# A change to a kernel

A Trainium2 kernel in raw Bass. Each change is traced through the code before it is run; then its result is given, and at the end why.

## The inputs

From the reference program:

~~~python
kernel_name = 'mk_sandwich_d1_jaxref_r8_e312d3'
~~~

The reference program's inputs, by name, type and shape:

~~~text
L0_attn_x: float32 [16, 256, 128]
L0_attn_W_qkv: float32 [128, 384]
L0_attn_b_qkv: float32 [384]
L0_attn_W_out: float32 [128, 128]
L0_attn_b_out: float32 [128]
L0_ffn_Wfc_s: float32 [128, 512]
L0_ffn_bfc_s: float32 [512]
L0_ffn_Wproj_s: float32 [512, 128]
L0_ffn_bproj_s: float32 [128]
L0_ffn_Wr: float32 [128, 8]
L0_ffn_Wfc: float32 [8, 128, 512]
L0_ffn_bfc: float32 [8, 512]
L0_ffn_Wproj: float32 [8, 512, 128]
L0_ffn_bproj: float32 [8, 128]
~~~

## The kernel

This version passes the check below. Parts that the changes do not touch are left out, as marked.

~~~python
from contextlib import ExitStack
import concourse.bass as bass
from concourse import mybir
F32 = mybir.dt.float32
F32R = mybir.dt.float32r
BF16 = mybir.dt.bfloat16
I32 = mybir.dt.int32
U32 = mybir.dt.uint32
ALU = mybir.AluOpType
ACT = mybir.ActivationFunctionType
AX = mybir.AxisListType
D = 128
L = 256
NB = 16
N = NB * L
NBLK = N // 128
NS = NB // 2
NE = 8
HC = 4
TS = 256
ES = N + TS
NT = (2 * N + NE * (TS - 1)) // TS
XR = 130
EW = 512 + 4 + 128 + 512
PADBITS = 1.0
NFT = 4
FSTEP = {3: 0, 5: 1, 7: 2, 9: 3, 11: 4, 13: 5, 14: 6, 15: 7}
# ... lines 28 to 30 left out
W_QKV, W_OUT, W_R, W_1, W_B1, W_2, W_B2 = 0, 384, 512, 520, 1032, 1036, 1548
W_N = W_B2 + 128
# ... lines 33 to 35 left out
    def need(self, kind, i, per=1):
        v = (i + 1) * per
        if i >= 0 and self.seen.get(kind, 0) < v:
            self.e.wait_ge(self.sems[kind], v)
            self.seen[kind] = v
    def done(self, ins, kind, by=1):
        ins.then_inc(self.sems[kind], by)
# ... lines 43 to 46 left out
def build(nc, ctx, x, cst, tok, wpk, brow, epk, out):
    def sb(name, shape, dt=F32):
        return ctx.enter_context(nc.sbuf_tensor(name, shape, dt))
# ... lines 50 to 58 left out
    WP = sb("WP", [128, W_N])
    EP = sb("EP", [128, NE * EW])
# ... lines 61 to 73 left out
    RS = [sb(f"RS{i}", [128, 2]) for i in range(2)]
    NM = [sb(f"NM{i}", [128, 2]) for i in range(2)]
# ... lines 76 to 101 left out
    XS = [sb(f"XS{i}", [128, 4, 2, XR]) for i in range(3)]
    XA = sb("XA", [128, NB, 256])
# ... lines 104 to 106 left out
    LG = [sb(f"LG{i}", [128, 4, 8]) for i in range(2)]
# ... lines 108 to 125 left out
    TCM = sb("TCM", [128, NT, 8])
    TCW = sb("TCW", [128, NT, 8])
    TE = sb("TE", [128, NT])
    TSU = sb("TSU", [128, NT])
    TJ = sb("TJ", [128, NT])
    TR = sb("TR", [128, NT])
    TP_ = sb("TP_", [128, 8])
    TRI = sb("TRI", [128, NT], I32)
    TWI = sb("TWI", [128, NT], I32)
    TPI = sb("TPI", [128, 8], I32)
# ... lines 136 to 142 stand in the diff
    YG += [t[:, :, :, :].rearrange("p b c d -> p (b c d)")[:, 0:1024] for t in XS[0:2]]
    YG = [t.rearrange("p (b c d) -> p b c d", b=4, c=2) for t in YG]
    ST4 = [sb(f"ST4{i}", [128, 4, 6]) for i in range(2)]
    MV4 = [sb(f"MV4{i}", [128, 4, 2]) for i in range(2)]
    VE4 = [sb(f"VE4{i}", [128, 4]) for i in range(2)]
# ... lines 148 to 151 left out
    P = [ctx.enter_context(nc.psum_tensor(f"P{i}", [128, 512], F32)) for i in range(8)]
# ... lines 153 to 161 left out
    sem("st1", "ag1", "ve1", "r1", "nm1", "xn", "xt", "xT", "qk", "vp", "rl", "E", "V", "F", "KV")
    sem("kc", "cu", "s0", "qt", "qT", "sbm", "in", "dm", "dr", "de", "rc", "pm", "nr", "n1", "a")
    sem("at", "aT", "o", "sq", "ve2", "r2", "x1", "st3", "ag3", "ve3", "r3", "nm3", "xs", "x2t", "hi", "lg")
    sem("f1", "g", "f2", "sh")
    sem("lgc", "mx", "mi", "dg", "ge", "g1a", "g1", "g2", "if", "mk", "ms", "mc", "rk", "rb", "pd", "sl", "si", "aux", "sc0", "sc1", "sc2")
    sem("ne", "t1", "t2", "tc", "tle", "tcc", "tcm", "tcw", "te", "tsu", "tj", "tr", "tl", "dpad")
    sem(*[f"xg{i}" for i in range(NX)], "w1h", "w1l", "bt", "bxt", "bhi", "blo", "b1", "bg", "b2", "yb", "ys")
# ... lines 169 to 178 left out
    with nc.Block() as block:
        @block.sync
        def _(e):
# ... lines 182 to 188 left out
            for i in range(NE):
                e.dma_start(EP[:, i * EW:(i + 1) * EW], epk[:, i, :]).then_inc(sems[f"dep{i}"], 16)
# ... lines 191 to 194 left out
            for i in range(NE):
                r = e.value_load(TPI[0:1, i:i + 1], min_val=0, max_val=NE * ES - TS)
                e.dma_start(xd[bass.ds(r, TS), :].rearrange("(j p) c -> p j c", p=128), PAD[:, :, :])\
# ... lines 198 to 201 left out
            for t in range(NT):
# ... lines 203 to 208 left out
                e.dma_start(XG[k][:, :, :], xd[bass.ds(r, TS), :].rearrange("(j p) c -> p j c", p=128))\
                    .then_inc(sems[f"xg{k}"], 16)
            for i in range(3):
                q.need(f"sy{i}", (NT - 1 - i) // 3, 32)
# ... lines 213 to 220 left out
        def _(e):
            q = Eng(e, sems)
            e.dma_start(BR[:, :], brow).then_inc(sems["dbr"], 16)
            e.dma_start(WP[:, 0:512], wpk[:, 0:512]).then_inc(sems["dwp"], 16)
            e.dma_start(WP[:, 512:W_N], wpk[:, 512:W_N]).then_inc(sems["dwf"], 16)
            e.dma_start(TOK[:, :], tok).then_inc(sems["dtok"], 16)
            def xn(i):
                q.need("nm1", i)
                q.need("xt", i - 2)
                for j in range(2):
                    m = e.activation(XN[i % 2][:, j, :], X[:, 2 * i + j, :], ACT.Identity,
                                     bias=NM[i % 2][:, j:j + 1], scale=RS[i % 2][:, j:j + 1])
                q.done(m, "xn")
            def xT(i):
                q.need("xt", i)
# ... lines 236 to 249 stand in the diff
                q.done(e.activation(V[i % 2][:, :, :], P[2][:, 0:256].rearrange("p (j n) -> p j n", j=2), ACT.Copy),
                       "V")
            def qT(i):
                q.need("qt", i)
                q.need("in", i - 1)
                q.done(e.activation(QT[:, :], P[0][:, 0:128], ACT.Copy), "qT")
            def aT(i):
                q.need("at", i)
                q.need("o", i - 2)
                q.done(e.activation(AT[i % 2][:, :, :], P[0][:, 0:256].rearrange("p (j t) -> p j t", j=2), ACT.Copy),
                       "aT")
            def sq(i):
                q.need("o", i)
                q.need("ve2", i - 2)
                for j in range(2):
                    if i or j:
                        q.need("sq", 2 * i + j - 1)
                    q.done(e.activation(SQ[:, :], P[6][:, j * 128:(j + 1) * 128], ACT.Square,
                                        accum_out=SS[i % 2][:, j:j + 1]), "sq")
            def xs(i):
                s = i // 2
                q.need("nm3", i)
                if s >= 3:
                    q.need(f"sc{s % 3}", s // 3 - 1, 128)
                for j in range(2):
                    m = e.activation(XS[s % 3][:, (2 * i + j) % 4, :, 0:128],
                                     X[:, 2 * i + j, :].unsqueeze(1).broadcast_to([128, 2, 128]), ACT.Identity,
                                     bias=NM3[i % 2][:, j:j + 1], scale=R3[i % 2][:, j:j + 1])
# ... lines 278 to 284 stand in the diff
                q.done(e.activation(GE[s % 2][:, :], DG[s % 2][:, :], ACT.Exp), "ge")
            def gelu(i, half, bank):
                q.need("f2", i - 2)
                for c in (2 * half, 2 * half + 1):
                    q.need("f1", 4 * i + c | 1)
                    q.done(e.activation(H[i % 2][:, c, :], P[bank][:, (c % 2) * 256:(c % 2) * 256 + 256],
                                        ACT.Gelu_apprx_tanh, bias=WP[:, W_B1 + c:W_B1 + c + 1]), "g")
            def sh(i, bank):
                q.need("f2", i)
                q.done(e.activation(SH[:, 2 * i:2 * i + 2, :], P[bank][:, 0:256].rearrange("p (j n) -> p j n", j=2),
                                    ACT.Copy), "sh")
            def rtile_hi(t):
# ... lines 297 to 300 left out
                q.done(e.activation(XH[t % 3][:, :], P[5 * (t % 2)][:, 0:256], ACT.Copy), "bhi")
            def rtile_gelu(t):
                q.need("b2", t - 2)
                if t < 2:
                    q.need("f2", NB - NFT - 1)
                q.need("bt", t)
                for c in range(HC):
# ... lines 308 to 314 stand in the diff
                    q.need(f"sy{t % 3}", t // 3 - 1, 32)
                for j in range(2):
# ... lines 317 to 344 stand in the diff
                sh(i, 2)
            rtile_hi(0)
            rtile_hi(1)
            rtile_gelu(0)
            for t in range(NT):
                if t + 2 < NT:
                    rtile_hi(t + 2)
                if t + 1 < NT:
                    rtile_gelu(t + 1)
                rtile_ys(t)
            def zn(g):
                q.need("nm4", g)
                q.need("ou", g - 2)
                for j in range(4):
                    m = e.activation(ZN[g % 2][:, j, :], SH[:, 4 * g + j, :], ACT.Identity,
                                     bias=NM4[g % 2][:, j:j + 1], scale=R4[g % 2][:, j:j + 1])
                q.done(m, "zn")
            gelu(NB - NFT, 0, 1)
            gelu(NB - NFT, 1, 2)
            g = 0
            for i in range(NB - NFT, NB):
                if i + 1 < NB:
                    b = 1 + 2 * ((i + 1 - NB + NFT) % 2)
                    gelu(i + 1, 0, b)
                    gelu(i + 1, 1, b + 1)
                sh(i, 6 + (i % 2))
# ... lines 371 to 376 left out
        def _(e):
# ... lines 378 to 384 left out
            def setup():
# ... lines 386 to 392 left out
                cw(e.tensor_scalar(WP[:, W_QKV:W_QKV + 128], WP[:, W_QKV:W_QKV + 128], s, None, ALU.mult), False)
                cw(e.tensor_scalar(BR[:, 0:128], BR[:, 0:128], s, None, ALU.mult))
                cw(e.tensor_scalar(BR[:, 0:256], BR[:, 0:256], 1e-4, None, ALU.add))
                cw(e.tensor_reduce(WM[:, 0:1], WP[:, W_OUT:W_OUT + 128], AX.X, ALU.add))
                cw(e.tensor_scalar(WM[:, 1:2], WM[:, 0:1], 1.0 / 128, None, ALU.mult))
                cw(e.tensor_scalar(WP[:, W_OUT:W_OUT + 128], WP[:, W_OUT:W_OUT + 128], WM[:, 1:2], None,
                                   ALU.subtract), False)
                cw(e.tensor_reduce(BM[:, 0:1], BR[:, 384:512], AX.X, ALU.add))
# ... lines 401 to 404 left out
                cw(e.scalar_tensor_tensor(BRR[:, :], BR[:, :], CS[0:2, C_UW:C_UW + 1], BT[:, :], ALU.mult, ALU.add),
# ... lines 406 to 411 left out
            def st1(i):
                q.need(f"dx{XOF[i]}", 0, 16)
                for j in range(2):
                    m = e.bn_stats(ST[i % 2][:, j, :], X[:, 2 * i + j, :])
                q.done(m, "st1")
            def ag1(i):
                q.need("st1", i)
                q.need("nm1", i - 2)
                for j in range(2):
                    m = e.bn_aggr(MV[i % 2][:, j, :], ST[i % 2][:, j, :])
                q.done(m, "ag1")
            def ve1(i):
                q.need("ag1", i)
                q.need("r1", i - 2)
                q.done(e.tensor_scalar(VE[i % 2][:, :], MV[i % 2][:, :, 1], 1e-5, None, ALU.add), "ve1")
            def nm1(i):
                q.need("r1", i)
                q.need("xn", i - 2)
                q.done(e.scalar_tensor_tensor(NM[i % 2][:, :], MV[i % 2][:, :, 0], -1.0, RS[i % 2][:, :],
                                              ALU.mult, ALU.mult), "nm1")
            def feat(i):
                q.need("E", i)
                if i >= 3:
                    q.need("KV", 2 * (i - 3) + 1)
                    q.need("qt", i - 3)
                    q.need("s0", i - 3)
                    q.need("pm", 4 * (i - 3) + 3)
                q.done(e.scalar_tensor_tensor(F[i % 3][:, :, :], P[1][:, :].rearrange("p (j n) -> p j n", j=2), 1e-4,
                                              EX[i % 2][:, :, :], ALU.max, ALU.add), "F")
            def dm(i):
                q.need("kc", i)
                q.need("dr", i - 1)
                q.done(e.tensor_tensor(DT[:, :, :], P[5][:, 0:256].rearrange("p (j n) -> p j n", j=2),
                                       F[i % 3][:, :, 0:128], ALU.mult), "dm")
            def dr(i):
                q.need("dm", i)
                q.need("rc", i - 2)
                q.done(e.tensor_reduce(DN[i % 2][:, :, :], DT[:, :, :].rearrange("p j (h e) -> p j h e", e=8), AX.X,
                                       ALU.add), "dr")
            def de(i):
                q.need("dr", i)
                q.done(e.tensor_scalar(DN[i % 2][:, :, :], DN[i % 2][:, :, :], 1e-6, None, ALU.add), "de")
            def rc(i):
                q.need("de", i)
                q.need("a", i - 2)
                q.done(e.reciprocal(RD[i % 2][:, :, :], DN[i % 2][:, :, :]), "rc")
            def sbm(i):
                q.need("s0", i)
                q.need("in", i - 1)
                q.done(e.tensor_tensor(SBM[:, :], P[5][:, 256:384], BMASK, ALU.mult), "sbm")
            def pm(u):
                i, j, hf = u // 4, (u // 2) % 2, u % 2
                q.need("cu", u)
                qv = F[i % 3][:, j, 64 * hf:64 * hf + 64].rearrange("p (h e) -> p h e", e=8)
                q.need("nr", 2 * i + j - 2)
                q.done(e.tensor_tensor(PR[j][:, 512 * hf:512 * hf + 512].rearrange("p (h f e) -> p h f e", f=8, e=8),
                                       P[3 + u % 2][:, :].rearrange("p (h f e) -> p h f e", f=8, e=8),
                                       qv.unsqueeze(2).broadcast_to([128, 8, 8, 8]), ALU.mult), "pm")
            def nr(b):
                i, j = b // 2, b % 2
                q.need("pm", 2 * b + 1)
                q.need("a", i - 2)
                q.done(e.tensor_reduce(NU[i % 2][:, j, :], PR[j][:, :].rearrange("p (a e) -> p a e", e=8), AX.X,
                                       ALU.add), "nr")
            def n1(i):
                q.need("nr", 2 * i + 1)
                q.need("in", i)
                q.done(e.tensor_tensor(NU[i % 2][:, 1, :], NU[i % 2][:, 1, :], P[5][:, 0:128], ALU.add), "n1")
            def aa(i):
                q.need("n1", i)
                q.need("rc", i)
                q.need("at", i - 2)
# ... lines 484 to 487 left out
            def ve2(i):
                q.need("sq", 2 * i + 1)
                q.need("r2", i - 2)
                q.done(e.tensor_scalar(VE2[i % 2][:, :], SS[i % 2][:, :], 1.0 / 128, 1e-5, ALU.mult, ALU.add), "ve2")
            def x1(i):
                q.need("r2", i)
                q.need("xn", i)
                for j in range(2):
                    m = e.scalar_tensor_tensor(X[:, 2 * i + j, :], P[6][:, 128 * j:128 * j + 128],
                                               R2[i % 2][:, j:j + 1], X[:, 2 * i + j, :], ALU.mult, ALU.add)
                q.done(m, "x1")
            def st3(i):
                q.need("x1", i)
# ... lines 501 to 503 left out
            def ag3(i):
                q.need("st3", i)
                q.need("nm3", i - 2)
# ... lines 507 to 509 left out
            def ve3(i):
                q.need("ag3", i)
                q.need("r3", i - 2)
                q.done(e.tensor_scalar(VE3[i % 2][:, :], MV3[i % 2][:, :, 1], 1e-5, None, ALU.add), "ve3")
            def nm3(i):
                q.need("r3", i)
                q.need("xs", i - 2)
                q.done(e.scalar_tensor_tensor(NM3[i % 2][:, :], MV3[i % 2][:, :, 0], -1.0, R3[i % 2][:, :],
                                              ALU.mult, ALU.mult), "nm3")
            def lgc(i):
                s = i // 2
# ... lines 521 to 527 stand in the diff
                lg = LG[k]
                q.need("dg", s - 2)
                q.need("if", s - 2)
                for b in range(4):
                    m = e.max(MX[k][:, b, :], lg[:, b, :])
# ... lines 533 to 535 left out
                for b in range(4):
                    m = e.max_index(MI[k][:, b, :], MX[k][:, b, :], lg[:, b, :])
# ... lines 538 to 542 left out
                q.need("rk", s - 2)
# ... lines 544 to 552 left out
                q.done(e.tensor_reduce(MS[:, :], MK[k][:, :, :, :].rearrange("p b c e -> p e (b c)"), AX.X, ALU.add),
                       "ms")
                q.need("ms", s)
                q.need("rk", s - 1)
                q.done(e.tensor_tensor(MC[k][:, :], MC[1 - k][:, :], MS[:, :], ALU.add), "mc")
            def route_b(s):
                k = s % 2
                g = XS[s % 3]
# ... lines 561 to 565 left out
                q.need("rk", s)
                q.need("pd", s - 2)
                q.done(e.tensor_tensor(RB[k][:, :, :], P[5][:, 0:32].rearrange("p (b e) -> p b e", e=8),
                                       CS[:, C_BASE:C_BASE + 8].unsqueeze(1).broadcast_to([128, 4, 8]), ALU.add),
                       "rb")
                q.need("rb", s)
# ... lines 572 to 576 left out
                q.done(e.tensor_reduce(SL[k][:, :, :], PD[k][:, :, :, :], AX.X, ALU.add), "sl")
                q.need("sl", s)
                q.done(e.tensor_copy(SI[s % 3][:, :, :], SL[k][:, :, :]), "si")
            def route_g(s):
                k = s % 2
                g = XS[s % 3]
                q.need("ge", s)
                q.need("g1", s - 2)
                q.done(e.tensor_scalar(G1[k][:, :], GE[k][:, :], 1.0, None, ALU.add), "g1a")
                q.need("g1a", s)
                q.done(e.reciprocal(g[:, :, 0, 129:130].rearrange("p b o -> p (b o)"), G1[k][:, :]), "g1")
                q.need("g1", s)
                q.done(e.tensor_tensor(g[:, :, 1, 129:130].rearrange("p b o -> p (b o)"), GE[k][:, :],
                                       g[:, :, 0, 129:130].rearrange("p b o -> p (b o)"), ALU.mult), "g2")
            def tiles():
                for i in range(NE):
                    q.need(f"dep{i}", 0, 16)
                b2 = EP[:, :].rearrange("p (e w) -> p e w", w=EW)[:, :, 516:644]
                cw(e.tensor_tensor(b2, b2, WP[:, W_B2:W_B2 + 128].unsqueeze(1).broadcast_to([128, NE, 128]), ALU.add))
                q.need("ne", 0)
                ne = P[5][:, 0:8]
                q.done(e.tensor_scalar(TI1[:, :], ne, float(TS - 1), None, ALU.add), "t1")
                q.done(e.tensor_tensor(TP_[:, :], ne, CS[:, C_BASE:C_BASE + 8], ALU.add), "tr")
                q.need("t1", 0)
                q.done(e.tensor_scalar(TI2[:, :], TI1[:, :], 8, None, ALU.logical_shift_right), "t2")
                q.need("tr", 0)
# ... lines 603 to 610 left out
                q.done(e.tensor_reduce(TCC[:, :], TLE[:, :, :], AX.X, ALU.add), "tcc")
                q.need("tcc", 0)
                tio = CS[:, C_TI:C_TI + NT]
                q.done(e.tensor_tensor(TCM[:, :, :], TCC[:, :].unsqueeze(1).broadcast_to([128, NT, 8]),
                                       tio.unsqueeze(2).broadcast_to([128, NT, 8]), ALU.is_le), "tcm")
                q.need("tcm", 0)
                q.done(e.tensor_tensor(TCW[:, :, :], TCM[:, :, :], tcb.broadcast_to([128, NT, 8]), ALU.mult), "tcw")
                q.done(e.tensor_reduce(TE[:, :], TCM[:, :, :], AX.X, ALU.add), "te")
                q.need("tcw", 0)
                q.done(e.tensor_reduce(TSU[:, :], TCW[:, :, :], AX.X, ALU.add), "tsu")
# ... lines 621 to 626 left out
                q.done(e.scalar_tensor_tensor(TR[:, :], TE[:, :], float(ES), TJ[:, :], ALU.mult, ALU.add), "tr")
                q.need("tr", 1)
                q.done(e.tensor_scalar(TRI[:, :], TR[:, :], float(NE * ES), None, ALU.min), "tl")
                q.done(e.tensor_scalar(TWI[:, :], TE[:, :], float(NE - 1), float(EW), ALU.min, ALU.mult), "tl")
                q.need("tl", 2)
            def rt_weights(t):
                r = e.value_load(TWI[0:1, t:t + 1], min_val=0, max_val=(NE - 1) * EW)
# ... lines 634 to 647 stand in the diff
                    q.need("b1", 4 * (t - 3) + 3)
                q.done(e.tensor_tensor(XL[t % 3][:, :], P[5 * (t % 2)][:, 0:256],
                                       XH[t % 3][:, :].bitcast(F32), ALU.subtract), "blo")
            def rt_yb(t):
                q.need("b2", t)
# ... lines 653 to 659 stand in the diff
                q.need("sh", 2 * g + 1)
                q.done(e.tensor_tensor(SH[:, 4 * g:4 * g + 4, :], SH[:, 4 * g:4 * g + 4, :], YG[g][:, :, 0, :],
                                       ALU.add), "z1")
            def z2(g):
                q.need("z1", g)
                q.done(e.tensor_tensor(SH[:, 4 * g:4 * g + 4, :], SH[:, 4 * g:4 * g + 4, :], YG[g][:, :, 1, :],
                                       ALU.add), "z2")
# ... lines 667 to 677 left out
            def ve4(g):
                q.need("ag4", g)
                q.need("r4", g - 2)
                q.done(e.tensor_scalar(VE4[g % 2][:, :], MV4[g % 2][:, :, 1], 1e-5, None, ALU.add), "ve4")
            def nm4(g):
                q.need("r4", g)
# ... lines 684 to 751 stand in the diff
            rt_lo(0)
            rt_lo(1)
# ... lines 754 to 762 stand in the diff
                    ag4(g - 1)
                z2(g)
                if g >= 1:
                    ve4(g - 1)
# ... lines 767 to 773 left out
        def _(e):
# ... lines 775 to 780 left out
            def r1(i):
                q.need("xn", i - 2)
                pw(RS[i % 2][:, :], VE[i % 2][:, :], "r1", i, ("ve1", i))
            def r2(i):
                q.need("x1", i - 2)
                pw(R2[i % 2][:, :], VE2[i % 2][:, :], "r2", i, ("ve2", i))
            def r3(i):
                q.need("xs", i - 2)
                pw(R3[i % 2][:, :], VE3[i % 2][:, :], "r3", i, ("ve3", i))
# ... lines 790 to 802 left out
            def scat(s, half):
                q.need("si", s)
                q.need("aux", s)
                q.need("g2", s)
                q.need("xs", 2 * s + 1)
                for b in (2 * half, 2 * half + 1):
                    for c in range(2):
                        e.indirect_dma_start(xd[:, :], bass.IndirectOffsetOnAxis(ap=SI[s % 3][:, b, c:c + 1], axis=0),
                                             XS[s % 3][:, b, c, :], None).then_inc(sems[f"sc{s % 3}"], 16)
            def rt_sc(t):
                q.need("ys", t)
                for j in range(2):
                    e.indirect_dma_start(yd[:, :], bass.IndirectOffsetOnAxis(
                        ap=XG[t % NX][:, j, 128:129].bitcast(I32), axis=0), YS[t % 3][:, j, :], None,
                        bounds_check=2 * N - 1, oob_is_err=False).then_inc(sems[f"sy{t % 3}"], 16)
            def fin_o(g):
                q.need("zn", g)
                if g >= 3:
                    q.need(f"do{g % 3}", g // 3 - 1, 16)
# ... lines 822 to 841 stand in the diff
                r4(g)
                if g >= 1:
                    fin_o(g - 1)
            fin_o(NS - 1)
        @block.tensor
        def _(e):
            q = Eng(e, sems)
            def tr(dst, src, **kw):
# ... lines 850 to 863 stand in the diff
                for j in range(2):
                    d = P[1][:, 256 * j:256 * j + 256]
# ... lines 866 to 873 stand in the diff
                    m = mm(d, XT[i % 2][:, j, :], WP[:, W_QKV + 256:W_QKV + 384], False, True)
                q.done(m, "vp")
            def kc(i):
                q.need("F", i)
                f = F[i % 3]
                mm(P[5][:, 0:128], TRIM, f[:, 0, 128:256])
                mm(P[5][:, 128:256], ONEM, f[:, 0, 128:256], True, False)
                q.done(mm(P[5][:, 128:256], TRIM, f[:, 1, 128:256], False, True), "kc")
            def cu(u):
                b, hf = u // 2, u % 2
                q.need("KV", b)
                q.need("pm", u - 2)
                kvv = KV[b % 4][:, :, :, :].rearrange("p h f e -> p (h f e)")
                q.done(mm(P[3 + u % 2][:, :], TRIM, kvv[:, 512 * hf:512 * hf + 512]), "cu")
            def s0(i):
                q.need("V", i)
                q.need("F", i)
                q.need("n1", i - 1)
# ... lines 892 to 916 stand in the diff
                    m = mm(d, AT[i % 2][:, j, :], WP[:, W_OUT:W_OUT + 128], False, True)
# ... lines 918 to 943 stand in the diff
                mm(R, STB[:, :], m[:, :, 0, :], True, False)
                mm(R, STB[:, :], m[:, :, 1, :], False, False)
                for d in range(1, 4):
                    for c in range(2):
                        mm(R[:, 8 * d:32], ONB[:, :], m[:, 0:4 - d, c, :], False, False)
                q.done(mm(R, ONB[:, :], MC[1 - k][:, :].unsqueeze(1).broadcast_to([128, 4, 8]), False, True), "rk")
            def f1(i, half, bank):
                q.need("hi", i)
                for c in (2 * half, 2 * half + 1):
                    q.done(mm(P[bank][:, 256 * (c % 2):256 * (c % 2) + 256], WP[:, W_1 + 128 * c:W_1 + 128 * c + 128],
                              XA[:, i, :]), "f1")
            def f2(i, bank):
                for j in range(2):
                    d = P[bank][:, 128 * j:128 * j + 128]
                    for c in range(HC):
                        q.need("g", 4 * i + c)
                        m = mm(d, H[i % 2][:, c, 128 * j:128 * j + 128], WP[:, W_2 + 128 * c:W_2 + 128 * c + 128],
                               c == 0, c == HC - 1)
                q.done(m, "f2")
            def ne():
                q.need("mc", NS - 1)
                q.need("rb", NS - 1)
                q.done(mm(P[5][:, 0:8], ONB[:, :], MC[(NS - 1) % 2][:, :]), "ne")
            def rt_xt(t):
# ... lines 968 to 970 left out
                for j in range(2):
                    m = tr(P[5 * (t % 2)][:, 128 * j:128 * j + 128], XG[t % NX][:, j, 0:128])
                q.done(m, "bxt")
            def rt_1(t):
# ... lines 975 to 977 left out
                for c in range(HC):
                    bk = 1 + 2 * (t % 2) + c // 2
                    if t >= 2:
                        q.need("bg", 4 * (t - 2) + c | 1)
                    d = P[bk][:, 256 * (c % 2):256 * (c % 2) + 256]
                    wh, wl = (W1T[t % 2][:, s, 128 * c:128 * c + 128] for s in range(2))
                    mm(d, wh, XH[t % 3][:, :], True, False)
                    mm(d, wh, XL[t % 3][:, :], False, False)
                    q.done(mm(d, wl, XH[t % 3][:, :], False, True), "b1")
            def rt_2(t):
                r = e.value_load(TWI[0:1, t:t + 1], min_val=0, max_val=(NE - 1) * EW)
                offs = [e.snap(r + 644 + 128 * c) for c in range(HC)]
                q.need("yb", t - 1)
                for c in range(HC):
                    q.need("bg", 4 * t + c)
                    for j in range(2):
                        m = mm(P[6 + j][:, 0:128], H[t % 2][:, c, 128 * j:128 * j + 128],
# ... lines 995 to 1036 stand in the diff
                if i == n0:
                    q.need("F", NB - 1)
                f1(i, 1, 1)
                q.need("sh", i - 1)
                f2(i, 2)
            ne()
            q.need("aT", NB - 1)
# ... lines 1044 to 1046 left out
            q.need("sh", n1 - 1)
            q.need("pm", 4 * NB - 1)
            q.need("g", 4 * n1 - 1)
            q.need("lgc", NB - 1)
            rt_1(0)
            for t in range(NT):
                if t + 2 < NT:
                    rt_xt(t + 2)
                if t + 1 < NT:
                    rt_1(t + 1)
                rt_2(t)
            q.need("bg", 4 * NT - 1)
            f1(n1, 0, 1)
            f1(n1, 1, 2)
            q.need("yb", NT - 1)
            for i in range(n1, NB):
                if i + 1 < NB:
                    b = 1 + 2 * ((i + 1 - n1) % 2)
                    if i > n1:
                        q.need("g", 4 * (i - 1) + 3)
                    f1(i + 1, 0, b)
                    f1(i + 1, 1, b + 1)
                if i >= n1 + 2:
                    q.need("sh", i - 2)
                f2(i, 6 + (i % 2))
def kernel(L0_attn_x, L0_attn_W_qkv, L0_attn_b_qkv, L0_attn_W_out, L0_attn_b_out, L0_ffn_Wfc_s, L0_ffn_bfc_s,
# ... lines 1073 to 1086 left out
    cst[:, C_TI:C_TI + NT] = np.arange(NT)
# ... lines 1088 to 1113 left out
~~~

## The check

Each version is built for the chip and then run in the instruction-level simulator with its race detector on. The run must end, and the outputs must be finite and agree with the reference within bounds. A version can fail by a data race, a semaphore race, a deadlock, NaN or inf, wrong values, a read of memory that it has not written, or a refusal by the build. The simulator fills memory that was never written with NaN and refuses most reads of bytes that still belong to an earlier tile.

## Change 1, to the kernel above

~~~diff
--- before.py
+++ after.py
@@ -136,7 +136,7 @@
     NX = 8
     XG = [sb(f"XG{i}", [128, 2, XR]) for i in range(NX)]
     W1T = [sb(f"W1T{i}", [128, 2, 512], F32R) for i in range(2)]
-    BT12 = [sb(f"BT12{i}", [128, 132]) for i in range(2)]
+    BT12 = [sb(f"BT12{i}", [128, 132]) for i in range(3)]
     YB = NU
     YS = AT + XN[0:1]
     YG = [t[:, :, :, :].rearrange("p h f e -> p (h f e)") for t in KV] + [t[:, :] for t in PR]
@@ -236,14 +236,16 @@
                 q.need("vp", i - 2)
                 q.done(e.activation(XT[i % 2][:, :, :], P[0][:, 0:256].rearrange("p (j t) -> p j t", j=2), ACT.Copy),
                        "xT")
-            def EV(i):
+            def relu(i):
                 q.need("qk", i)
                 q.need("E", i - 1)
                 q.done(e.activation(RL[:, :, :], P[1][:, :].rearrange("p (j n) -> p j n", j=2), ACT.Relu,
                                     bias=WM[:, 2:3], scale=-1.0), "rl")
+            def exp(i):
                 q.need("rl", i)
                 q.need("F", i - 2)
                 q.done(e.activation(EX[i % 2][:, :, :], RL[:, :, :], ACT.Exp, scale=-1.0), "E")
+            def vcopy(i):
                 q.need("vp", i)
                 q.need("KV", 2 * (i - 2) + 1)
                 q.need("s0", i - 2)
@@ -278,7 +280,7 @@
                 q.done(m, "xs")
             def hi(i):
                 q.need("x2t", i)
-                q.done(e.activation(XA[:, i, :], P[6][:, 0:256], ACT.Copy), "hi")
+                q.done(e.activation(XA[:, i, :], P[7][:, 0:256], ACT.Copy), "hi")
             def ge(s):
                 q.need("dg", s)
                 q.need("g2", s - 2)
@@ -308,7 +310,7 @@
                     q.need("b1", 4 * t + c | 1)
                     bk = 1 + 2 * (t % 2) + c // 2
                     q.done(e.activation(H[t % 2][:, c, :], P[bk][:, (c % 2) * 256:(c % 2) * 256 + 256],
-                                        ACT.Gelu_apprx_tanh, bias=BT12[t % 2][:, c:c + 1]), "bg")
+                                        ACT.Gelu_apprx_tanh, bias=BT12[t % 3][:, c:c + 1]), "bg")
             def rtile_ys(t):
                 q.need("yb", t)
                 if t >= 3:
@@ -317,28 +319,31 @@
                     m = e.activation(YS[t % 3][:, j, :], YB[t % 2][:, j, :], ACT.Copy,
                                      scale=XG[t % NX][:, j, 129:130])
                 q.done(m, "ys")
-            for k in range(-2, NB + 2):
+            for k in range(-2, NB + 3):
                 if k - 1 in FSTEP:
                     sh(FSTEP[k - 1], 2)
-                if 0 <= k + 1 < NB:
-                    xn(k + 1)
+                if 0 <= k - 2 < NB:
+                    xs(k - 2)
+                    hi(k - 2)
                 if 0 <= k < NB:
                     qT(k)
                 if 0 <= k + 1 < NB:
-                    xT(k + 1)
+                    relu(k + 1)
                 if 0 <= k - 1 < NB:
-                    xs(k - 1)
-                    hi(k - 1)
+                    aT(k - 1)
                 if 0 <= k + 1 < NB:
-                    EV(k + 1)
-                if k >= 3 and k % 2 == 1:
-                    ge((k - 3) // 2)
+                    exp(k + 1)
+                    vcopy(k + 1)
+                if k >= 4 and k % 2 == 0:
+                    ge((k - 4) // 2)
+                if 0 <= k - 1 < NB:
+                    sq(k - 1)
+                if 0 <= k + 2 < NB:
+                    xn(k + 2)
+                    xT(k + 2)
                 if k in FSTEP:
                     gelu(FSTEP[k], 0, 7)
-                    gelu(FSTEP[k], 1, 7)
-                if 0 <= k < NB:
-                    aT(k)
-                    sq(k)
+                    gelu(FSTEP[k], 1, 6)
             for i in range(len(FSTEP), NB - NFT):
                 gelu(i, 0, 7)
                 gelu(i, 1, 1)
@@ -521,7 +526,7 @@
                 q.need("lg", i)
                 q.need("mi", s - 2)
                 q.done(e.tensor_copy(LG[s % 2][:, 2 * (i % 2):2 * (i % 2) + 2, :],
-                                     P[6][:, 256:272].rearrange("p (b e) -> p b e", e=8)), "lgc")
+                                     P[7][:, 256:272].rearrange("p (b e) -> p b e", e=8)), "lgc")
             def route_a(s):
                 q.need("lgc", 2 * s + 1)
                 k = s % 2
@@ -634,14 +639,15 @@
                 k = t % 2
                 if t >= 2:
                     q.need("b1", 4 * (t - 2) + 3)
-                    q.need("bg", 4 * (t - 2) + 3)
                     q.need("w1l", t - 2)
-                    q.need("yb", t - 2)
+                if t >= 3:
+                    q.need("bg", 4 * (t - 3) + 3)
+                    q.need("yb", t - 3)
                 q.done(e.tensor_copy(W1T[k][:, 0, :], EP[:, bass.ds(r, 512)]), "w1h")
                 q.need("w1h", t)
                 q.done(e.tensor_tensor(W1T[k][:, 1, :], EP[:, bass.ds(r, 512)], W1T[k][:, 0, :].bitcast(F32),
                                        ALU.subtract), "w1l")
-                q.done(e.tensor_copy(BT12[k][:, :], EP[:, bass.ds(r + 512, 132)]), "bt")
+                q.done(e.tensor_copy(BT12[t % 3][:, :], EP[:, bass.ds(r + 512, 132)]), "bt")
             def rt_lo(t):
                 q.need("bhi", t)
                 if t >= 3:
@@ -653,7 +659,7 @@
                 q.need("ys", t - 2)
                 bk = 6
                 for j in range(2):
-                    m = e.tensor_tensor(YB[t % 2][:, j, :], P[bk + j][:, 0:128], BT12[t % 2][:, 4:132], ALU.add)
+                    m = e.tensor_tensor(YB[t % 2][:, j, :], P[bk + j][:, 0:128], BT12[t % 3][:, 4:132], ALU.add)
                 q.done(m, "yb")
             def z1(g):
                 q.need(f"yg{g}", 0, 16)
@@ -684,68 +690,73 @@
                 q.need("zn", g - 2)
                 q.done(e.scalar_tensor_tensor(NM4[g % 2][:, :], MV4[g % 2][:, :, 0], -1.0, R4[g % 2][:, :],
                                               ALU.mult, ALU.mult), "nm4")
-            st1(0)
-            st1(1)
-            ag1(0)
-            ag1(1)
-            ve1(0)
-            ve1(1)
+            def first(i):
+                st1(i)
+                ag1(i)
+                ve1(i)
+            first(0)
+            first(1)
+            first(2)
             nm1(0)
+            nm1(1)
             setup()
-            for k in range(-1, NB + 2):
-                a_, b_, n_ = 0 <= k < NB, 0 <= k - 1 < NB, 0 <= k + 1 < NB
+            for k in range(-1, NB + 3):
+                a_, b_, c_ = 0 <= k < NB, 0 <= k - 1 < NB, 0 <= k - 2 < NB
+                n_, m_ = 0 <= k + 1 < NB, 0 <= k + 3 < NB and k >= 0
+                if a_:
+                    dm(k)
+                if m_:
+                    st1(k + 3)
+                if a_:
+                    dr(k)
+                if m_:
+                    ag1(k + 3)
+                if a_:
+                    de(k)
+                if m_:
+                    ve1(k + 3)
+                if a_:
+                    rc(k)
+                    sbm(k)
+                if c_:
+                    nm3(k - 2)
+                if a_:
+                    pm(4 * k)
+                    if k + 2 < NB:
+                        nm1(k + 2)
+                    pm(4 * k + 1)
+                if n_:
+                    feat(k + 1)
+                if c_:
+                    lgc(k - 2)
+                if a_:
+                    pm(4 * k + 2)
+                if k >= 4 and k % 2 == 0:
+                    route_b((k - 4) // 2)
+                if a_:
+                    nr(2 * k)
+                if b_:
+                    ve2(k - 1)
+                if a_:
+                    pm(4 * k + 3)
                 if b_:
                     x1(k - 1)
-                if n_ and k >= 0:
-                    nm1(k + 1)
-                if a_:
-                    dm(k)
+                if a_:
+                    nr(2 * k + 1)
                 if b_:
                     st3(k - 1)
-                if a_:
-                    dr(k)
+                if k >= 3 and k % 2 == 1:
+                    route_a((k - 3) // 2)
                 if b_:
                     ag3(k - 1)
                 if a_:
-                    de(k)
+                    n1(k)
                 if b_:
                     ve3(k - 1)
                 if a_:
-                    rc(k)
-                    sbm(k)
-                    pm(4 * k)
-                    pm(4 * k + 1)
-                if b_:
-                    nm3(k - 1)
-                if a_:
-                    pm(4 * k + 2)
-                if k >= 3 and k % 2 == 1:
-                    route_b((k - 3) // 2)
-                if a_:
-                    pm(4 * k + 3)
-                    nr(2 * k)
-                if n_:
-                    feat(k + 1)
-                if b_:
-                    lgc(k - 1)
-                if k >= 2 and k % 2 == 0:
-                    route_a(k // 2 - 1)
-                if a_:
-                    nr(2 * k + 1)
-                if 0 <= k + 2 < NB and k >= 0:
-                    st1(k + 2)
-                if a_:
-                    n1(k)
-                if 0 <= k + 2 < NB and k >= 0:
-                    ag1(k + 2)
-                if a_:
                     aa(k)
-                if k >= 3 and k % 2 == 1:
-                    route_g((k - 3) // 2)
-                if 0 <= k + 2 < NB and k >= 0:
-                    ve1(k + 2)
-                if a_:
-                    ve2(k)
+                if k >= 4 and k % 2 == 0:
+                    route_g((k - 4) // 2)
             tiles()
             rt_weights(0)
             rt_weights(1)
@@ -754,9 +765,8 @@
             for t in range(NT):
                 if t + 2 < NT:
                     rt_lo(t + 2)
+                    rt_weights(t + 2)
                 rt_yb(t)
-                if t + 2 < NT:
-                    rt_weights(t + 2)
             for g in range(NS):
                 z1(g)
                 if g >= 1:
@@ -822,20 +832,20 @@
                 q.done(e.tensor_tensor(OU[g % 3][:, :, :], ZN[g % 2][:, :, :], X[:, 4 * g:4 * g + 4, :], ALU.add),
                        "ou")
             q.done(e.memset(MH[:, :], -0.5), "mh")
-            r1(0)
-            r1(1)
-            for k in range(-1, NB + 3):
+            for i in range(3):
+                r1(i)
+            for k in range(-1, NB + 5):
+                if k >= 5:
+                    scat((k - 5) // 2, (k - 5) % 2)
+                if 0 <= k + 3 < NB and k >= 0:
+                    r1(k + 3)
                 if 0 <= k - 1 < NB:
-                    r3(k - 1)
+                    r2(k - 1)
                 if 0 <= k + 1 < NB:
                     kv(2 * k + 2)
                     kv(2 * k + 3)
-                if 0 <= k + 2 < NB and k >= 0:
-                    r1(k + 2)
-                if 0 <= k < NB:
-                    r2(k)
-                if k >= 3:
-                    scat((k - 3) // 2, (k - 3) % 2)
+                if 0 <= k - 1 < NB:
+                    r3(k - 1)
             for t in range(NT):
                 rt_sc(t)
             for g in range(NS):
@@ -850,14 +860,17 @@
                 return e.matmul(dst, src, ID, start=True, stop=True, is_transpose=True)
             def mm(dst, lhsT, rhs, start=True, stop=True):
                 return e.matmul(dst, lhsT, rhs, start=start, stop=stop)
+            def nf(k):
+                return sum(1 for j in FSTEP if j < k)
             def proj_t(i):
                 q.need("dcst", 0, 16)
                 q.need("xn", i)
-                q.need("qT", i - 1)
+                q.need("aT", i - 3)
+                q.need("xT", i - 1)
                 for j in range(2):
                     m = tr(P[0][:, 128 * j:128 * j + 128], XN[i % 2][:, j, :])
                 q.done(m, "xt")
-            def proj(i):
+            def proj_qk(i):
                 q.need("cw", 13)
                 q.need("xT", i)
                 q.need("F", i - 1)
@@ -866,8 +879,9 @@
                     mm(d, ONE2[:, :], BRR[:, 0:256], True, False)
                     m = mm(d, XT[i % 2][:, j, :], WP[:, W_QKV:W_QKV + 256], False, True)
                 q.done(m, "qk")
+            def proj_v(i):
                 q.need("V", i - 1)
-                q.need("sh", sum(1 for k in FSTEP if k < i - 1) - 1)
+                q.need("sh", nf(i - 1) - 1)
                 for j in range(2):
                     d = P[2][:, 128 * j:128 * j + 128]
                     mm(d, ONE2[:, :], BRR[:, 256:384], True, False)
@@ -892,25 +906,26 @@
                 q.done(mm(P[5][:, 256:384], F[i % 3][:, 0, 128:256], V[i % 2][:, 0, :]), "s0")
             def qt(i):
                 q.need("F", i)
-                q.need("aT", i - 1)
+                q.need("xT", min(i + 1, NB - 1))
                 q.done(tr(P[0][:, 0:128], F[i % 3][:, 1, 0:128]), "qt")
             def inter(i):
                 q.need("qT", i)
                 q.need("sbm", i)
                 q.need("dm", i)
-                if i >= 3 and i % 2 == 1:
-                    q.need("rb", (i - 3) // 2)
+                if i >= 4 and i % 2 == 0:
+                    q.need("rb", (i - 4) // 2)
                 q.done(mm(P[5][:, 0:128], QT[:, :], SBM[:, :]), "in")
             def at(i):
                 q.need("a", i)
-                q.need("xT", min(i + 1, NB - 1))
-                q.need("qT", i)
+                q.need("qT", min(i + 1, NB - 1))
                 for j in range(2):
                     m = tr(P[0][:, 128 * j:128 * j + 128], A[i % 2][:, j, :])
                 q.done(m, "at")
             def o(i):
                 q.need("aT", i)
-                q.need("lgc", i - 1)
+                q.need("x1", i - 1)
+                q.need("sq", 2 * i - 1)
+                q.need("g", 4 * nf(i + 1) - 1)
                 for j in range(2):
                     d = P[6][:, 128 * j:128 * j + 128]
                     mm(d, ONE2[:, :], BRR[:, 384:512], True, False)
@@ -918,26 +933,26 @@
                 q.done(m, "o")
             def x2t(i):
                 q.need("xs", i)
-                q.need("sq", 2 * i + 1)
-                q.need("x1", i)
+                q.need("lgc", i - 1)
+                q.need("g", 4 * nf(i + 2) - 1)
                 s = i // 2
                 for j in range(2):
-                    m = tr(P[6][:, 128 * j:128 * j + 128], XS[s % 3][:, (2 * i + j) % 4, 0, 0:128])
+                    m = tr(P[7][:, 128 * j:128 * j + 128], XS[s % 3][:, (2 * i + j) % 4, 0, 0:128])
                 q.done(m, "x2t")
             def lg(i):
                 q.need("dwf", 0, 16)
                 q.need("hi", i)
                 for j in range(2):
-                    m = mm(P[6][:, 256 + 8 * j:264 + 8 * j], XA[:, i, 128 * j:128 * j + 128], WP[:, W_R:W_R + 8])
+                    m = mm(P[7][:, 256 + 8 * j:264 + 8 * j], XA[:, i, 128 * j:128 * j + 128], WP[:, W_R:W_R + 8])
                 q.done(m, "lg")
             def rk(s):
                 k = s % 2
                 q.need("mk", s)
                 q.need("mc", s - 1)
-                i = min(2 * s + 3, NB - 1)
+                i = min(2 * s + 4, NB - 1)
                 q.need("dm", i)
                 q.need("sbm", i)
-                if i < 2 * s + 3:
+                if i < 2 * s + 4:
                     q.need("n1", i)
                 R = P[5][:, 0:32]
                 m = MK[k]
@@ -995,42 +1010,51 @@
                                EP[:, bass.ds(offs[c], 128)], c == 0, c == HC - 1)
                 q.done(m, "b2")
             proj_t(0)
-            proj(0)
-            for k in range(0, NB + 2):
-                a_, b_, n_ = 0 <= k < NB, 0 <= k - 1 < NB, 0 <= k + 1 < NB
+            proj_qk(0)
+            proj_v(0)
+            proj_t(1)
+            for k in range(0, NB + 3):
+                a_, b_, c_, n_ = 0 <= k < NB, 0 <= k - 1 < NB, 0 <= k - 2 < NB, 0 <= k + 1 < NB
                 if a_:
                     s0(k)
                     kc(k)
                     cu(4 * k)
+                if n_:
+                    proj_qk(k + 1)
+                if a_:
+                    qt(k)
+                if c_:
+                    x2t(k - 2)
+                if a_:
                     cu(4 * k + 1)
-                    qt(k)
+                if c_:
+                    lg(k - 2)
+                if b_:
+                    at(k - 1)
                 if n_:
-                    proj_t(k + 1)
-                if k >= 3 and k % 2 == 1:
-                    rk((k - 3) // 2)
+                    proj_v(k + 1)
                 if a_:
                     cu(4 * k + 2)
+                if k >= 4 and k % 2 == 0:
+                    rk((k - 4) // 2)
+                if b_:
+                    o(k - 1)
+                if a_:
                     cu(4 * k + 3)
                     inter(k)
                 if k in FSTEP:
+                    q.need("lgc", min(k - 2, NB - 1))
                     f1(FSTEP[k], 0, 7)
-                if b_:
-                    x2t(k - 1)
-                if n_:
-                    proj(k + 1)
-                if b_:
-                    lg(k - 1)
+                if 0 <= k + 2 < NB:
+                    proj_t(k + 2)
                 if k in FSTEP:
-                    q.need("g", 4 * FSTEP[k] + 1)
-                    f1(FSTEP[k], 1, 7)
-                if a_:
-                    at(k)
-                    o(k)
-                if k in FSTEP:
+                    q.need("x1", min(k - 1, NB - 1))
+                    f1(FSTEP[k], 1, 6)
                     q.need("V", min(k + 1, NB - 1))
                     q.need("sh", FSTEP[k] - 1)
                     f2(FSTEP[k], 2)
             n0, n1 = len(FSTEP), NB - NFT
+            q.need("lgc", NB - 1)
             for i in range(n0, n1):
                 q.need("g", 4 * (i - 1) + 3)
                 f1(i, 0, 7)
~~~

### Trace

1. Hunks in order.
 - `BT12` grows from 2 to 3 buffers of 132 floats.
 - `EV` splits into `relu`, `exp`, `vcopy`.
 - `hi` reads P[7], not P[6]; the gelu bias uses `BT12[t % 3]`.
 - The scalar loop runs to NB+2; xs, hi, ge, aT and sq move later, xn earlier; FFN half 1 uses bank 6.
 - `lgc` reads P[7]. `rt_weights` and `rt_yb` use `t % 3`.
 - The vector loop is reordered: `first(2)`, stats three ahead, ve2/x1/st3 for k-1, nm3/lgc for k-2, routing one trip later.
 - The tile loop calls `rt_weights(t+2)` before `rt_yb(t)`.
 - The gpsimd loop is reordered, to NB+4.
 - Tensor: `proj_t`, `qt`, `at` waits on P[0]; `o` on P[6]; `x2t` and `lg` on P[7]; `rk` and `inter` indices; f1 half 1 to bank 6.

2. Space: one `BT12` adds 528 bytes per partition. The total cannot be formed from the printed lines, and the growth is small.

3. P[0] carries proj_t, qt and at. Tensor order in trip k: qt(k), at(k-1), proj_t(k+2).
 - Trip 0: proj_t(0) and proj_t(1) ran before the loop; proj_t(1) waits `xT` 0. qt(0) waits xT(1), so proj_t(1)'s data is read out. No at. proj_t(2) waits `aT` -1 (no wait) and `xT` 1. It writes P[0][0:256], which still holds qt(0) in 0:128. Does anything make qT(0) finish first? The printed proj_t waits are dcst, xn(2), aT(i-3), xT(i-1). The old wait `qT` i-1 is gone. In trip 0 there is inter(0) before proj_t(2), on the same tensor queue, and inter waits `qT` 0. That closes it.
 - Trip k: at(k-1) waits `qT` min(k, 15), after qt(k). Then proj_t(k+2) waits `aT` k-1. qt(k+1) waits xT(k+2). Cyclic and complete.
 - Last: k=14, proj_t(16) is absent; qt(15) waits xT(15), while P[0] last held at(13), written at trip 14. proj_t(15) came at trip 13. Does qt(15) wait for aT(13)? Between them, tensor trip 14 holds o(13), which waits `aT` 13. Closed. at(15) at trip 16 follows at(14) at trip 15; o(14) waits aT(14) first.

4. Scalar order against it. Trip k: xs(k-2), hi(k-2), qT(k), relu(k+1), aT(k-1), exp, vcopy(k+1), ge, sq(k-1), xn(k+2), xT(k+2), gelu.
 - Is there a cycle? Tensor trip k: proj_qk(k+1), qt(k), x2t(k-2), lg(k-2), at(k-1), proj_v, o(k-1), inter(k), f1, proj_t(k+2).
 - hi(k-2) is ahead of qT(k); x2t(k-2) waits xs(k-2), fine. relu needs qk(k+1), which waits xT(k+1), scalar's previous trip. aT needs at(k-1), which needs aa(k-1) from vector trip k-1 and qT(k), earlier on scalar. vcopy needs vp(k+1), issued after at. sq needs o(k-1), which waits x1(k-2), sq(k-2). xT(k+2) needs proj_t(k+2), after inter(k), which needs sbm(k) and dm(k).
 - xn(k+2) at k=-2 and -1 needs nm1(0), nm1(1), both ahead of `setup`. The scalar trip -1 runs relu(0) before xn(1), and relu(0) needs proj_qk(0), which waits `cw` 13 from setup; nothing in setup needs xn(1). But tensor proj_qk(0), proj_v(0), then proj_t(1) needs xn(1), after exp(0) and vcopy(0). vcopy(0) needs vp(0), issued earlier. No cycle.

5. Vector trip k. dm(k) needs kc(k), which needs F(k): feat(k+1) lies in the prior trip.
 - nm1(k+2) waits r1(k+2) on gpsimd and xn(k). first(2) supplies ve1(2), and gpsimd starts with r1(0..2); r1(2) waits `xn` 0, and xn(0) needs only nm1(0). ve1(2) waits r1(0); ag1(2) waits nm1(0)! In `first(2)`, ag1 calls `q.need("nm1", 0)`, but vector issues nm1(0) after `first(2)`. 
 - Question: does that block the engine? `need` computes `v = (i + 1) * per`, so i = 0 gives v = 1. `seen` has no `nm1` on this queue, so `wait_ge(nm1, 1)` is emitted.
 - The only printed increment of `nm1` is `q.done(..., "nm1")` inside `nm1(i)`, by the Vector engine. Its first call, `nm1(0)`, stands after `first(2)` in the same program. The wait precedes its own producer on one in-order queue; the Trainium skill states that VectorE's queue is strict FIFO.
 - By hand: st1(0), ag1(0) with i-2 = -2 (no wait), ve1(0); st1(1), ag1(1) with -1 (no wait), ve1(1); st1(2) needs X's load only; ag1(2) waits st1 >= 3, then nm1 >= 1. nm1 is 0 and stays 0.

6. Could another engine raise it? gpsimd r1(0) and r1(1) raise `r1`, and r1(2) waits `xn` 1 from scalar. Scalar xn(0) waits nm1 >= 1 too. Tensor proj_t(0) waits xn. All end waiting on Vector. The removed text called ag1 only for 0 and 1 before nm1(0), with indices -2 and -1, so no such wait arose there. `Eng.need` and `ag1` are printed and neither is altered by the diff, so the stop does not rest on the omitted lines.

7. The loop's later stats are sound in this respect: ag1(k+3) in trip k waits nm1(k+1), issued in trip k-1, or before `setup` for k = 0. Only the prologue's third call is misplaced.

8. P[6] and P[7].
 - o(k-1) waits x1(k-2), sq(k-2) and the gelus of the earlier FSTEP trips. f1 half 1 waits `x1` k-1, and sq(k-1) is reached through ve2, r2 and x1.
 - f1 half 0 on P[7] waits `lgc` k-2; x2t waits lgc(k-3) and the gelus through nf(k). These close.

9. `BT12`: rt_weights(t) waits `bg` and `yb` of t-3, the previous user of slot t % 3. At t=2 the slot is fresh. rt_weights(t+2) before rt_yb(t) waits b1(t), yb(t-1): yb(t-1) is already issued, and b1(t) comes from rt_1(t), issued before rt_2(t). These close.

10. Weighing: the bank and slot changes examined close. The prologue does not: Vector waits for an increment that only its own later instruction makes, on every schedule, before any output is stored. The run is expected to stop with the engines waiting.

Verdict before the run: it deadlocks (chance of passing: 3 in 100).

### Result

The version deadlocked.

~~~text
DeadlockException: Deadlock detected!
simulate(): machine quiescent with 21 timeline(s) still parked — deadlock:
  core 0 I-2146: parked on SemWait { wait: SyncWait { sync_type: semaphore, id: 125, ant_name: Some("s_nm1"), wait_mode: sem_ge_imm, wait_value: Some(1), wait_reg: None }, receive_overhead_ns: 7 }
  core 0 I-4956: parked on SemWait { wait: SyncWait { sync_type: semaphore, id: 126, ant_name: Some("s_xn"), wait_mode: sem_ge_imm, wait_value: Some(1), wait_reg: None }, receive_overhead_ns: 8 }
  core 0 I-5712: parked on SemWait { wait: SyncWait { sync_type: semaphore, id: 126, ant_name: Some("s_xn"), wait_mode: sem_ge_imm, wait_value: Some(1), wait_reg: None }, receive_overhead_ns: 29 }
  core 0 I-67: parked on SemWait { wait: SyncWait { sync_type: semaphore, id: 119, ant_name: Some("s_pad"), wait_mode: sem_ge_imm, wait_value: Some(2), wait_reg: None }, receive_overhead_ns: 0 }
  core 0 I-861: parked on SemWait { wait: SyncWait { sync_type: semaphore, id: 125, ant_name: Some("s_nm1"), wait_mode: sem_ge_imm, wait_value: Some(1), wait_reg: None }, receive_overhead_ns: 8 }
[cut]
~~~

## Trying a fix

Step 5 found this. Of the two parks on `s_nm1` at 1, one is `ag1(2)`, the other `xn(0)`; both `s_xn` parks follow. The cut message names no engines. The repair must issue `nm1(0)` before `first(2)`; the printed loop calls already have that order.

~~~diff
--- before.py
+++ after.py
@@ -697,6 +697,6 @@
             first(0)
             first(1)
+            nm1(0)
             first(2)
-            nm1(0)
             nm1(1)
             setup()
~~~

`nm1(0)` needs only `r1(0)`, which follows `ve1(0)`. It then releases `ag1(2)` and `xn(0)`, and `r1(2)` gets both `xn(0)` and `ve1(2)`. No count or space changes, and the protection of the statistics buffers stays. The risk is a second fault in the reordered main loop that the early stop hid, or one in left-out lines; the printed waits traced across all queues show no cycle and no unguarded bank. Chance of passing: 83 in 100.

The patched version passed the check.

The run confirms that issuing `nm1(0)` before `first(2)` removes the deadlock and that no second fault stood behind it in the simulator; the patched version was not run on a chip. The patch cures the fault: no wait is dropped and none is added. It gives up only that `st1(2)` could be issued before Vector's wait for `r1(0)`. The "must" of the try was too strict: `nm1(0)` had to come before `ag1(2)`, not before the whole of `first(2)`. The printed loop calls need no such mending.

## Why change 1 failed

An in-order queue cannot wait for an increment that only a later instruction of the same queue makes. The Trainium skill's PSUM page calls the VectorE queue strict FIFO, so the wait cannot be overtaken. In the kernel before the change the prologue called `ag1` for 0 and 1 only, whose indices -2 and -1 emit no wait. A chip would hang too, because the cycle lies in the program's own semaphores; not run.

The trace in hindsight. The forecast of the deadlock was right, and by the true cause; steps 5 and 6 decided it. Step 4 rightly lists nm1(0) and nm1(1) as "both ahead of `setup`", and its "No cycle" holds for the Scalar and Tensor orders that it weighed, but it overlooks that `first(2)` stands ahead of both calls on Vector and blocks them. Step 5 slips in one index: the F(k) that kc(k) needs is made by feat(k), which trip k-1 calls, while feat(k+1) stands in trip k itself; the verdict does not rest on it. The pass of the patched version agrees, for the simulator, with the closings on banks and `BT12` in steps 3, 8 and 9, though no run tested those hunks alone.

To carry over. When a software-pipelined prologue is extended by one more item, evaluate each helper's wait at the new index, and check that a wait which was empty before is not now met only by a later instruction on the same in-order queue, directly or through other queues.
